# A change to a kernel

A Trainium2 kernel in Tile. Each change is traced through the code before it is run; then its result is given, and at the end why.

## The inputs

From the reference program:

~~~python
kernel_name = 'mk_adaln_attn_ffn_d2_seqx_r4_903e4a'
~~~

The reference program's inputs, by name, type and shape:

~~~text
x: float32 [8, 512, 256]
cond_1024: float32 [8, 256]
L0_cond_weight: float32 [1, 256, 256, 1]
L0_attn_adj_rows: int32 [32768]
L0_attn_adj_cols: int32 [32768]
L0_attn_adj_vals: float32 [32768]
L0_attn_wq: float32 [256, 64]
L0_attn_wk: float32 [256, 64]
L0_attn_wv_w: float32 [256, 256]
L0_attn_wv_b: float32 [256]
L0_attn_qkv_w: float32 [256, 1536]
L0_attn_out_w: float32 [512, 256]
L0_attn_out_b: float32 [256]
L0_attn_conv_w: float32 [8, 1, 33, 1]
L0_cond2_Wx: float32 [256, 1024]
L0_cond2_Wh: float32 [256, 1024]
L0_cond2_b: float32 [1024]
L0_ffn_Wq: float32 [256, 1024]
L0_ffn_bq: float32 [1024]
L0_ffn_Wk: float32 [256, 1024]
L0_ffn_bk: float32 [1024]
L0_ffn_Wv: float32 [256, 1024]
L0_ffn_bv: float32 [1024]
L0_ffn_Wr: float32 [256, 16]
L0_ffn_br: float32 [16]
L0_ffn_Wo: float32 [256, 256]
L0_ffn_bo: float32 [256]
L1_cond_base_up: float32 [256, 256]
L1_cond_base_down: float32 [256, 256]
L1_cond_ln_gamma: float32 [256]
L1_cond_ln_beta: float32 [256]
L1_cond_W1: float32 [256, 256]
L1_cond_bias1: float32 [256]
L1_cond_W2: float32 [256, 8192]
L1_cond_bias2: float32 [8192]
L1_attn_norm_weight: float32 [256]
L1_attn_w_qkv: float32 [3072, 256]
L1_attn_w_out: float32 [256, 1024]
L1_attn_persist_mem: float32 [16, 4, 64]
L1_cond2_Wx: float32 [256, 256]
L1_cond2_Wh: float32 [256, 256]
L1_cond2_b: float32 [256]
L1_ffn_gate_w: float32 [256, 16]
L1_ffn_gate_b: float32 [16]
L1_ffn_shared_wg: float32 [256, 128]
L1_ffn_shared_wu: float32 [256, 128]
L1_ffn_shared_wd: float32 [128, 256]
L1_ffn_experts_wg: float32 [16, 256, 128]
L1_ffn_experts_wu: float32 [16, 256, 128]
L1_ffn_experts_wd: float32 [16, 128, 256]
~~~

## The kernel

This version passes the check below. Parts that the changes do not touch are left out, as marked.

~~~python
from contextlib import ExitStack
import numpy as np
import concourse.bass as bass
import concourse.tile as tile
from concourse import mybir
from concourse.masks import make_causal_mask, make_identity
F32 = mybir.dt.float32
I32 = mybir.dt.int32
U32 = mybir.dt.uint32
AF = mybir.ActivationFunctionType
ALU = mybir.AluOpType
AX = mybir.AxisListType
PSUM = bass.MemoryType.PSUM
DRAM = bass.MemoryType.DRAM
P = 128
B = 8
S = 512
D = 256
# ... lines 19 to 21 left out
class State:
    def __init__(self, tc, inp, es):
        self.tc, self.nc, self.inp = tc, tc.nc, inp
        nc = self.nc
        c = es.enter_context(tc.tile_pool(name="const", bufs=1))
        self.ident = c.tile([P, P], F32, name="ident")
        make_identity(nc, self.ident)
# ... lines 29 to 39 left out
        with tc.tile_pool(name="c_ps", bufs=1, space=PSUM) as ps:
            pt = ps.tile([P, 2, B], F32, name="pt")
            for k in range(2):
                nc.tensor.transpose(pt[:, k, :], self.cond[:, k * P : (k + 1) * P], self.ident[:B, :B])
            nc.vector.tensor_copy(self.condT, pt)
            ph = ps.tile([P, 2, B], F32, name="ph")
            for k in range(2):
                nc.tensor.transpose(ph[:, k, :], condp[:, k * P : (k + 1) * P], self.ident[:B, :B])
            nc.vector.tensor_copy(self.h0T, ph)
    def pool(self, es, name, bufs=1, space=None):
        if space is None:
            return es.enter_context(self.tc.tile_pool(name=name, bufs=bufs))
        return es.enter_context(self.tc.tile_pool(name=name, bufs=bufs, space=space))
def bcast_rows(ap, parts, dims, offset=0):
    return bass.AP(ap.tensor, ap.offset + offset, [[0, parts]] + [list(d) for d in dims])
# ... lines 55 to 58 left out
def nystrom(K, dr, ps, pq, denseT, xgT):
    nc, inp = K.nc, K.inp
    ident, ones = K.ident, K.ones
    mm = nc.tensor.matmul
    H, PR, M = 8, 4, 64
    with ExitStack() as es:
        npool = K.pool(es, "n")
        big = K.pool(es, "n_big", 7)
        sp = K.pool(es, "n_s", 2)
# ... lines 68 to 77 left out
        nc.vector.tensor_reduce(
            pooled.rearrange("p c m -> p (c m)"),
            denseT.rearrange("p c b (m l) -> p (c b m) l", l=8),
            AX.X,
# ... lines 82 to 85 left out
        for dst, base, sc in ((qlT, 0, 1.0 / 64.0), (klT, 512, 1.0 / 8.0)):
            for pr in range(PR):
# ... lines 88 to 90 left out
                nc.scalar.activation(dst[:, pr, :], pl, AF.Copy, scale=sc)
        a2 = big.tile([P, PR, B, M], F32, name="a2", tag="big")
        G2 = PR * B
        st2 = npool.tile([P, PR, B], F32, name="st2")
        for pr in range(PR):
            p2 = ps.tile([P, B, M], F32, name="p2", tag="mm")
            for hh in range(2):
                r = slice(hh * 64, hh * 64 + 64)
                for b in range(B):
                    mm(p2[r, b, :], qlT[r, pr, b * M : (b + 1) * M], klT[r, pr, b * M : (b + 1) * M], start=True, stop=True)
            nc.vector.tensor_reduce(st2[:, pr, :], p2, AX.X, ALU.max)
            nc.vector.tensor_tensor(a2[:, pr], p2, st2[:, pr, :].unsqueeze(2).to_broadcast([P, B, M]), ALU.subtract)
        a2f = a2.rearrange("p r b m -> p (r b) m")
        s2 = npool.tile([P, G2], F32, name="s2")
        nc.scalar.activation(a2f, a2f, AF.Exp)
        nc.vector.tensor_reduce(s2, a2f, AX.X, ALU.add)
        nc.vector.reciprocal(s2, s2)
        nc.vector.tensor_tensor(a2f, a2f, s2.unsqueeze(2).to_broadcast([P, G2, M]), ALU.mult)
        mx = npool.tile([P, 2], F32, name="mx")
        nc.vector.memset(mx, 0.0)
        nc.vector.tensor_reduce(s2, a2f, AX.X, ALU.add)
        nc.vector.tensor_reduce(mx[:, 0:1], s2, AX.X, ALU.max)
# ... lines 113 to 117 left out
        for pr in range(PR):
            pc = pq.tile([2, S], F32, name="pc", tag="pq")
            mm(pc, halves, a2[:, pr].rearrange("p b m -> p (b m)"), start=True, stop=True)
            nc.vector.tensor_reduce(cm[:, pr : pr + 1], pc, AX.X, ALU.max)
        nc.vector.tensor_reduce(mx[0:2, 1:2], cm, AX.X, ALU.max)
        pm = pq.tile([1, 2, P], F32, name="pm", tag="pq")
        for i in range(2):
            nc.tensor.transpose(pm[:, i, :], mx[:, i : i + 1], ident)
        m12 = npool.tile([1, 2], F32, name="m12")
        nc.vector.tensor_reduce(m12, pm, AX.X, ALU.max)
        rsc = npool.tile([1, 1], F32, name="rsc")
        nc.vector.tensor_tensor(rsc, m12[:, 0:1], m12[:, 1:2], ALU.mult)
        nc.vector.reciprocal(rsc, rsc)
# ... lines 131 to 136 left out
        for dst, base, sc in ((qT, 0, 1.0 / 8.0), (kT, 512, 1.0)):
            for pr in range(PR):
# ... lines 139 to 141 left out
                nc.scalar.activation(dst[:, pr, :], pl, AF.Copy, scale=sc)
# ... lines 143 to 149 left out
        for pr in range(PR):
            p3 = ps.tile([P, S], F32, name="p3", tag="mm")
            for hh in range(2):
                r = slice(hh * 64, hh * 64 + 64)
                mm(p3[r, :], qlT[r, pr, 0:M], kT[r, pr, :], start=True, stop=True)
            nm = sp.tile([P, 1], F32, name="nm")
            sm = sp.tile([P, 1], F32, name="sm")
            e3 = sp.tile([P, S], F32, name="e3")
            nc.vector.tensor_reduce(nm, p3, AX.X, ALU.max, negate=True)
            nc.scalar.activation(e3, p3, AF.Exp, bias=nm, accum_out=sm)
            nc.vector.reciprocal(sm, sm)
            pt3 = ps.tile([P, 4, P], F32, name="pt3", tag="mm")
            for c in range(4):
                nc.tensor.transpose(pt3[:, c, :], e3[:, c * P : (c + 1) * P], ident)
# ... lines 164 to 170 left out
            nc.vector.tensor_scalar(kv[:, pr, :], pkv, sm, None, ALU.mult)
        eyes = npool.tile([P, PR, M], F32, name="eyes")
        for hh in range(2):
            r = slice(hh * 64, hh * 64 + 64)
            for pr in range(PR):
                nc.gpsimd.tensor_copy(eyes[r, pr, :], ident[r, r])
# ... lines 177 to 179 left out
        def pairs(lhs, rhs, name):
            po = ps.tile([P, PR, M], F32, name=name, tag="mm")
            for hh in range(2):
                r = slice(hh * 64, hh * 64 + 64)
                for pr in range(PR):
                    mm(po[r, pr, :], lhs[r, pr, :], rhs[r, pr, :], start=True, stop=True)
            return po
        X = npool.tile([P, PR, M], F32, name="X")
        nc.gpsimd.tensor_copy(X, a2[:, :, 0, :])
        pX = pairs(X, eyes, "pX")
# ... lines 190 to 194 left out
        nc.vector.tensor_scalar(ZT, X, rs, None, ALU.mult)
        for it in range(6):
# ... lines 197 to 200 left out
            nc.scalar.copy(YT, pyt)
# ... lines 202 to 211 left out
            nc.scalar.activation(ZT, pzt, AF.Copy, scale=0.25)
# ... lines 213 to 216 left out
        for c in range(4):
            a1 = sp.tile([P, PR, 2, M], F32, name="a1")
            mx1 = sp.tile([P, 2, PR], F32, name="mx1")
            for hh in range(2):
                r = slice(hh * 64, hh * 64 + 64)
# ... lines 222 to 224 left out
                nc.vector.tensor_reduce(mx1[:, hh, :], p1, AX.X, ALU.max)
# ... lines 226 to 228 left out
            nc.scalar.activation(a1f, a1f, AF.Exp)
            nc.vector.tensor_reduce(sm1, a1f, AX.X, ALU.add)
            nc.vector.reciprocal(sm1, sm1)
            nc.gpsimd.tensor_tensor(a1f, a1f, sm1.unsqueeze(2).to_broadcast([P, H, M]), ALU.mult)
            pt1 = ps.tile([P, PR, P], F32, name="pt1", tag="mm")
            for pr in range(PR):
                nc.tensor.transpose(pt1[:, pr, :], a1[:, pr].rearrange("p h m -> p (h m)"), ident)
            nc.scalar.copy(a1T[:, :, c * P : (c + 1) * P], pt1)
        oT = big.tile([P, PR, S], F32, name="oT", tag="big")
        for pr in range(PR):
            po = ps.tile([P, S], F32, name="po", tag="mm")
            for hh in range(2):
                r = slice(hh * 64, hh * 64 + 64)
                mm(po[r, :], W2[r, pr, :], a1T[r, pr, :], start=True, stop=False)
            for hh in range(2):
                r = slice(hh * 64, hh * 64 + 64)
                h = 2 * pr + hh
                for j in range(4):
                    lo, hi = max(0, j * P - 16), min(S, j * P + 144)
                    at = lo - (j * P - 16)
                    mm(po[r, lo:hi], v[:, j, h * 64 : h * 64 + 64], toep[:, h, at : at + hi - lo], start=False, stop=(j == 3))
            nc.scalar.copy(oT[:, pr, :], po)
        for dc in range(2):
            pg = ps.tile([P, S], F32, name="pg", tag="mm")
            for pr in range(PR):
                mm(pg, outw[:, pr, dc * P : (dc + 1) * P], oT[:, pr, :], start=(pr == 0), stop=(pr == PR - 1))
            nc.vector.tensor_scalar(xgT[:, dc, :], pg, K.cols[:, dc : dc + 1], None, ALU.add)
def l0_attention(K):
    nc, tc, inp = K.nc, K.tc, K.inp
    ident, ones, xT = K.ident, K.ones, K.xT
    mm = nc.tensor.matmul
    with ExitStack() as es:
        dp = K.pool(es, "a_d")
        dr = K.pool(es, "a_dram", 1, DRAM)
        ps = K.pool(es, "a_ps", 6, PSUM)
        pq = K.pool(es, "a_pq", 2, PSUM)
# ... lines 265 to 271 left out
        with tc.tile_pool(name="a_wt", bufs=1) as tp, tc.tile_pool(name="a_e", bufs=3) as ep:
            wT = load_kp(nc, tp, inp["weightT"], "wT", 256)
            for b in range(B):
                et = ep.tile([P, 2, 512], F32, name="et")
# ... lines 276 to 278 left out
                for dc in range(2):
                    pt = ps.tile([P, 2, 2, P], F32, name="pt", tag="mm")
                    for k in range(2):
                        for lh in range(2):
                            at = lh * 256 + dc * P
                            nc.tensor.transpose(pt[:, k, lh, :], et[:, k, at : at + P], ident)
                    nc.scalar.copy(
                        xT[:, dc, b, :].rearrange("p (k i lh) -> p k lh i", k=2, lh=2), pt
                    )
                wy = ep.tile([P, 2, 256], F32, name="wy")
                sq = ep.tile([P, 2, 256], F32, name="sq")
# ... lines 290 to 295 left out
                rdn = ep.tile([P, 256], F32, name="rdn")
                nc.scalar.activation(rdn, pss, AF.Sqrt, bias=eps)
                nc.vector.reciprocal(rdn, rdn)
                wn = ep.tile([P, 2, 256], F32, name="wn")
                for k in range(2):
                    nc.gpsimd.tensor_tensor(wn[:, k, :], wy[:, k, :], rdn, ALU.mult)
                for dc in range(2):
                    pd = ps.tile([P, 2, 256], F32, name="pd", tag="mm")
                    for lh in range(2):
                        at = lh * 256 + dc * P
                        for k in range(2):
                            mm(pd[:, lh, :], et[:, k, at : at + P], wn[:, k, :], start=(k == 0), stop=(k == 1))
                    nc.vector.tensor_copy(
                        denseT[:, dc, b, :].rearrange("p (o lh) -> p lh o", lh=2), pd
                    )
        wq = load_kp(nc, dp, inp["wq"], "wq", 64)
# ... lines 312 to 315 left out
        rows = xp.tile([P, NE], I32, name="rows")
        colsi = xp.tile([P, NE], I32, name="colsi")
# ... lines 318 to 320 left out
        half = xp.tile([P, NE], I32, name="half")
# ... lines 322 to 332 left out
        idx = xp.tile([P, NE], I32, name="idx")
# ... lines 334 to 342 left out
        sp = K.pool(es, "a_s", 2)
# ... lines 344 to 347 left out
        for dst, w, sc in ((q0, wq, 1.0 / 8.0), (k0, wk, 1.0)):
# ... lines 349 to 351 left out
            nc.scalar.activation(dst, pl, AF.Copy, scale=sc)
# ... lines 353 to 361 left out
        GR = 32
        for g in range(NE // GR):
            gs = slice(g * GR, (g + 1) * GR)
            for c in range(g * GR, (g + 1) * GR):
                nc.gpsimd.indirect_dma_start(
# ... lines 367 to 369 left out
                    in_offset=bass.IndirectOffsetOnAxis(ap=idx[:, c : c + 1], axis=0),
                )
            con = sp.tile([P, GR], F32, name="con")
            nc.vector.tensor_tensor(con, gath[:, gs], vals[:, gs], ALU.mult)
            ohh = sp.tile([P, GR, 32], F32, name="ohh")
            ohl = sp.tile([P, GR, 16], F32, name="ohl")
            nc.vector.tensor_tensor(ohh, rhi[:, gs].unsqueeze(2).to_broadcast([P, GR, 32]), iota.unsqueeze(1).to_broadcast([P, GR, 32]), ALU.is_equal)
            nc.vector.tensor_tensor(ohl, rlo[:, gs].unsqueeze(2).to_broadcast([P, GR, 16]), iota[:, 0:16].unsqueeze(1).to_broadcast([P, GR, 16]), ALU.is_equal)
# ... lines 378 to 388 left out
        nc.vector.tensor_reduce(nmA, alpha, AX.X, ALU.max, negate=True)
        nc.scalar.activation(alpha, alpha, AF.Exp, bias=nmA, accum_out=smA)
        nc.vector.reciprocal(smA, smA)
        nc.vector.tensor_scalar(alpha, alpha, smA, None, ALU.mult)
        for b in range(B):
# ... lines 394 to 397 left out
            for dc in range(2):
                pv = ps.tile([P, S], F32, name="pv", tag="mm")
                for k in range(2):
                    mm(pv, wvw[:, k, dc * P : (dc + 1) * P], denseT[:, k, b, :], start=(k == 0), stop=(k == 1))
                nc.vector.scalar_tensor_tensor(xl[:, dc, :], pv, K.cols[:, 2 + dc : 3 + dc], alpha, ALU.add, ALU.mult)
            nc.scalar.activation(sw, xl, AF.Sigmoid, scale=-1.0)
# ... lines 404 to 407 left out
            for dc in range(2):
                nc.vector.scalar_tensor_tensor(xT[:, dc, b, :], xl[:, dc, :], 2.0, xT[:, dc, b, :], ALU.mult, ALU.add)
def lstm(K, hT, work):
    nc, inp = K.nc, K.inp
    ident, xT = K.ident, K.xT
    mm = nc.tensor.matmul
# ... lines 414 to 416 left out
    with ExitStack() as es:
        wp = K.pool(es, "l_w")
        sp = K.pool(es, "l_s", 3)
        rp = K.pool(es, "l_r", 2)
        xp = K.pool(es, "l_xw", 2)
        psx = K.pool(es, "l_px", 1, PSUM)
        psg = K.pool(es, "l_pg", 1, PSUM)
        wx = load_kp(nc, wp, inp["lstm_wx"], "wx", 1024)
        wh = load_kp(nc, wp, inp["lstm_wh"], "wh", 1024, eng=nc.scalar)
        bias = wp.tile([P, 1024], F32, name="bias")
        nc.sync.dma_start(out=bias, in_=inp["lstm_b"].partition_broadcast(P))
        for t, f, fg in ((wx, 0.5, None), (bias, 0.5, None), (wh, 0.25, 0.5)):
            t5 = t if t is bias else t.rearrange("p k n -> p (k n)")
# ... lines 430 to 436 left out
        pick = ident.rearrange("p (b t) -> p t b", b=B)
# ... lines 438 to 441 left out
        X = sp.tile([P, 4, 64], F32, name="X", tag="X")
        nc.vector.memset(X[:, 3, :], 0.0)
        def project(t0):
            xw = xp.tile([P, 1024], F32, name="xw", tag="xw")
            px = psx.tile([P, 1024], F32, name="px", tag="px")
            xc = xp.tile([P, 2, P], F32, name="xc", tag="xc")
            for k in range(2):
                nc.gpsimd.tensor_copy(xc[:, k].rearrange("p (b t) -> p b t", b=B), xT[:, k, :, t0 : t0 + XB])
            yield xw
            for n in range(2):
                for k in range(2):
                    mm(px[:, n * 512 : n * 512 + 512], xc[:, k], wx[:, k, n * 512 : n * 512 + 512], start=(k == 0), stop=(k == 1))
                    yield
            for n in range(4):
                c = slice(n * 256, n * 256 + 256)
                nc.vector.tensor_tensor(xw[:, c], px[:, c], bias[:, c], ALU.add)
                yield
# ... lines 459 to 464 left out
        proj = project(0)
        xw = next(proj)
        for _ in proj:
            pass
        proj = iter(())
        nxt = None
        extra = work()
        ring = None
        seed(0, xw)
        for t in range(S):
            if t % RB == 0:
                last = ring
                ring = rp.tile([P, RB, 2, 32], F32, name="ring", tag="ring")
            a, o = pga[t % 2], pgo[t % 2]
            for dst, lo, hi in ((a, 0, 192), (o, 192, 256)):
                for k in range(2):
                    hp = h0[:, k, :] if t == 0 else (ring[:, t % RB - 1, k, 0:B] if t % RB else last[:, RB - 1, k, 0:B])
                    for j in range(4):
                        mm(dst[32 * j : 32 * j + B], hp, wh[:, k, j * 256 + lo : j * 256 + hi], start=False, stop=(k == 1))
            nc.scalar.activation(X[:, 0:3, :], a, AF.Tanh)
            to = sp.tile([P, 64], F32, name="to", tag="to")
            nc.scalar.activation(to, o, AF.Tanh)
            if t + 1 < S:
                if t % XB == 0 and t + XB < S:
                    proj = project(t + XB)
                    nxt = next(proj)
                next(proj, None)
                if t % XB == XB - 1:
                    xw = nxt
                seed(t + 1, xw)
            pr = sp.tile([P, 2, 64], F32, name="pr", tag="pr")
            STT(pr, X[:, 0:2, :], 1.0, X[:, 2:4, :], ALU.add, ALU.mult)
            X = sp.tile([P, 4, 64], F32, name="X", tag="X")
            STT(X[:, 3, :], pr[:, 1, :], 0.5, pr[:, 0, :], ALU.mult, ALU.add)
            th = sp.tile([P, 64], F32, name="th", tag="th")
            nc.scalar.activation(th, X[:, 3, :], AF.Tanh, scale=0.5)
            h = sp.tile([P, 64], F32, name="h", tag="h")
            STT(h, to, 1.0, th, ALU.add, ALU.mult)
            nc.vector.transpose(ring[:, t % RB].rearrange("p k b -> p (k b)"), h)
            if t % RB == RB - 1:
                nc.gpsimd.tensor_scalar(
                    hT[:, :, :, t - RB + 1 : t + 1], ring[:, :, :, 0:B].rearrange("p t k b -> p k b t"), 0.5, None, ALU.mult
                )
# ... lines 508 to 520 stand in the diff
    mm = nc.tensor.matmul
# ... lines 522 to 534 stand in the diff
        nc.sync.dma_start(out=br, in_=inp["moh_br"].partition_broadcast(B))
        hsum = wp.tile([P, 2, B], F32, name="hsum")
        nc.vector.tensor_reduce(hsum, hT, AX.X, ALU.add)
        pl = pj.tile([B, NH], F32, name="pl", tag="pj")
        for k in range(2):
            mm(pl, hsum[:, k, :], wr[:, k, :], start=(k == 0), stop=(k == 1))
        lg = wp.tile([B, NH], F32, name="lg")
        nc.vector.scalar_tensor_tensor(lg, pl, 1.0 / S, br, ALU.mult, ALU.add)
        nm = wp.tile([B, 1], F32, name="nm")
        sm = wp.tile([B, 1], F32, name="sm")
        nc.vector.tensor_reduce(nm, lg, AX.X, ALU.max, negate=True)
        nc.scalar.activation(lg, lg, AF.Exp, bias=nm, accum_out=sm)
        nc.vector.reciprocal(sm, sm)
        nc.vector.tensor_scalar(lg, lg, sm, None, ALU.mult)
        top = wp.tile([B, 8], F32, name="top")
        topi = wp.tile([B, 8], U32, name="topi")
        nc.vector.max(out=top, in_=lg)
        nc.vector.max_index(out=topi, in_max=top, in_values=lg)
        gi = wp.tile([B, 2, NA], F32, name="gi")
        nc.scalar.activation(gi[:, 0, :], top[:, 0:NA], AF.Exp)
        nc.vector.tensor_reduce(sm, gi[:, 0, :], AX.X, ALU.add)
        nc.vector.tensor_scalar(sm, sm, float(NH - NA), None, ALU.add)
        nc.vector.reciprocal(sm, sm)
        nc.vector.tensor_scalar(gi[:, 0, :], gi[:, 0, :], sm, None, ALU.mult)
        nc.vector.tensor_copy(gi[:, 1, :], topi[:, 0:NA])
        gd = wp.tile([B, B, 2, NA], F32, name="gd")
        for b in range(B):
            nc.vector.tensor_scalar(gd[:, b], gi, ident[0:B, b : b + 1], None, ALU.mult)
        pb = pj.tile([P, B, 2, NA], F32, name="pb", tag="pj")
# ... lines 564 to 574 stand in the diff
            r = slice(64 * f, 64 * f + 64)
# ... lines 576 to 592 stand in the diff
                        out=w[:, k, s, :],
                        out_offset=None,
# ... lines 595 to 616 stand in the diff
                    at = (2 * cc + c) * P
# ... lines 618 to 653 stand in the diff
        self.wqkv = wp.tile([P, 2, 3072], F32, name="wqkv")
        self.wout = wp.tile([P, 8, D], F32, name="wout")
        self.down = wp.tile([P, 2, D], F32, name="down")
        self.up = wp.tile([P, 2, D], F32, name="up")
        self.cos = wp.tile([P, S], F32, name="cos")
        self.sin = wp.tile([P, S], F32, name="sin")
        self.pmk = wp.tile([P, 4, 2, 4], F32, name="pmk")
        self.pmkd = wp.tile([P, 4, 2, 16], F32, name="pmkd")
        self.pmo = wp.tile([64, D], F32, name="pmo")
        self.mask = wp.tile([P, 4 + S], F32, name="mask")
        self.wd = K.pool(es, "t_dram", 1, DRAM).tile([B, 8192], F32, name="wd")
def adaptive_weights(K, T):
    nc, inp = K.nc, K.inp
    nc.sync.dma_start(out=T.wqkv, in_=inp["w_qkvT"].rearrange("(k p) n -> p k n", p=P))
    nc.sync.dma_start(out=T.wout, in_=inp["w_outT"].rearrange("(k p) n -> p k n", p=P))
    nc.sync.dma_start(out=T.down, in_=inp["base_down"].rearrange("(k p) n -> p k n", p=P))
    nc.sync.dma_start(out=T.up, in_=inp["base_upT"].rearrange("(k p) n -> p k n", p=P))
    for t, n in ((T.cos, "cos"), (T.sin, "sin"), (T.pmk, "pm_k"), (T.pmkd, "pm_kd")):
        nc.sync.dma_start(out=t, in_=inp[n])
    nc.gpsimd.memset(T.mask[:, 0 : 4 + S - P], 0.0)
    make_causal_mask(nc, T.mask[:, 4 + S - P : 4 + S], NEG)
    yield
    mm = nc.tensor.matmul
    with ExitStack() as es:
        wp = K.pool(es, "d_w")
        sp = K.pool(es, "d_s", 3)
        ps = K.pool(es, "d_ps", 2, PSUM)
        pmv = wp.tile([P, 8, 64], F32, name="pmv")
        nc.sync.dma_start(out=pmv, in_=inp["pm_v"])
        pp = ps.tile([64, D], F32, name="pp", tag="ps")
        for pr in range(8):
            mm(pp, pmv[:, pr, :], T.wout[:, pr, :], start=(pr == 0), stop=(pr == 7))
        nc.vector.tensor_copy(T.pmo, pp)
        w1 = load_kp(nc, wp, inp["ada_w1"], "w1", 256)
        gam = wp.tile([B, D], F32, name="gam")
        bet = wp.tile([B, D], F32, name="bet")
        nc.sync.dma_start(out=gam, in_=inp["ln_gamma"].partition_broadcast(B))
        nc.sync.dma_start(out=bet, in_=inp["ln_beta"].partition_broadcast(B))
        st = wp.tile([B, 2], F32, name="st")
        xm = wp.tile([B, D], F32, name="xm")
        sq = wp.tile([B, D], F32, name="sq")
        eps = wp.tile([B, 1], F32, name="eps")
        nc.vector.memset(eps, 1e-5)
        nc.vector.tensor_reduce(st[:, 0:1], K.cond, AX.X, ALU.add)
        nc.vector.tensor_scalar(st[:, 0:1], st[:, 0:1], 1.0 / D, None, ALU.mult)
        nc.vector.tensor_scalar(xm, K.cond, st[:, 0:1], None, ALU.subtract)
        nc.scalar.activation(sq, xm, AF.Square, accum_out=st[:, 1:2])
        nc.scalar.activation(st[:, 1:2], st[:, 1:2], AF.Sqrt, bias=eps, scale=1.0 / D)
        nc.vector.reciprocal(st[:, 1:2], st[:, 1:2])
# ... lines 703 to 706 left out
        pt = ps.tile([P, 2, B], F32, name="pt", tag="ps")
        for k in range(2):
            nc.tensor.transpose(pt[:, k, :], xm[:, k * P : (k + 1) * P], K.ident[:B, :B])
        nc.vector.tensor_copy(cT, pt)
        hT = wp.tile([P, 2, B], F32, name="hT")
        for m in range(2):
# ... lines 713 to 715 left out
            nc.scalar.activation(hT[:, m, :], ph, AF.Gelu, bias=K.cols[:, 6 + m : 7 + m])
        for n in range(16):
            c = slice(n * S, (n + 1) * S)
# ... lines 719 to 723 left out
            for k in range(2):
                mm(pw, hT[:, k, :], w2[:, k, :], start=(k == 0), stop=(k == 1))
# ... lines 726 to 729 left out
class Attention:
    def __init__(self, K, T, es):
        self.K, self.T, nc = K, T, K.nc
# ... lines 733 to 737 left out
        self.qp = K.pool(es, "t_q", 2)
        self.rp = K.pool(es, "t_r", 3)
        self.mp = K.pool(es, "t_m", 9)
        self.ep = K.pool(es, "t_e", 8)
        self.op = K.pool(es, "t_o", 5)
        self.sp = K.pool(es, "t_s", 4)
        self.pmm = K.pool(es, "t_pm", 2, PSUM)
        self.ptr = K.pool(es, "t_pt", 2, PSUM)
        self.psc = K.pool(es, "t_sc", 4, PSUM)
        self.y, self.hn, self.q, self.k, self.v = {}, {}, {}, {}, {}
        self.sm, self.eT, self.oT, self.pme = {}, {}, {}, {}
    def bank(self, shape, name):
        return self.pmm.tile(shape, F32, name=name, tag="mm")
    def adapt(self, b):
        K, T, nc, mm = self.K, self.T, self.K.nc, self.K.nc.tensor.matmul
# ... lines 753 to 769 left out
        K, nc, mm = self.K, self.K.nc, self.K.nc.tensor.matmul
# ... lines 771 to 777 left out
    def norm(self, b):
        K, nc, mm, y = self.K, self.K.nc, self.K.nc.tensor.matmul, self.y
# ... lines 780 to 785 left out
        nc.scalar.activation(rstd, pn, AF.Sqrt, bias=self.eps, scale=1.0 / D)
        nc.vector.reciprocal(rstd, rstd)
# ... lines 788 to 790 left out
    def rotated(self, b, g, i):
        K, T, nc, mm = self.K, self.T, self.K.nc, self.K.nc.tensor.matmul
        off = 4 * i
        t = self.qp.tile([P, 2, off + S], F32, name="kt" if i else "qt", tag="kt" if i else "qt")
# ... lines 795 to 798 left out
        for h in range(2):
            pp = self.bank([P, S], "pp")
            for k in range(2):
                mm(pp, T.wqkv[:, k, 0 : 2048].rearrange("p (i g h n) -> p i g h n", i=2, g=4, h=2)[:, i, g, h], self.hn[b][:, k, :], start=(k == 0), stop=(k == 1))
            a = self.rp.tile([P, S], F32, name="ra", tag="ra")
            r = self.rp.tile([P, S], F32, name="rr", tag="rr")
            nc.vector.tensor_tensor(a, pp, T.cos, ALU.mult)
            nc.vector.tensor_tensor(r, pp, T.sin, ALU.mult)
            A.append(a)
            R.append(r)
        nc.gpsimd.tensor_tensor(t[:, 0, off : off + S], A[0], R[1], ALU.subtract)
        nc.gpsimd.tensor_tensor(t[:, 1, off : off + S], A[1], R[0], ALU.add)
    def values(self, b, g):
        T, nc, mm = self.T, self.K.nc, self.K.nc.tensor.matmul
        v = self.v[b, g] = self.vp.tile([P, 4, D], F32, name="v", tag="v")
        for cc in range(2):
            pv = self.bank([P, 2, D], "pv")
            for i in range(2):
                at = (2 * cc + i) * P
                for k in range(2):
                    mm(pv[:, i, :], self.hn[b][:, k, at : at + P], T.wqkv[:, k, 2048 + g * D : 2048 + (g + 1) * D], start=(k == 0), stop=(k == 1))
            nc.scalar.copy(v[:, 2 * cc : 2 * cc + 2, :], pv)
    def scores(self, b, g, c):
        T, nc, mm = self.T, self.K.nc, self.K.nc.tensor.matmul
        q, k = self.q[b, g], self.k[b, g]
        n = (c + 1) * P
        w = 4 + n
        at = slice(c * P, n)
        lo = 4 if c == 3 else 0
        pe = [self.psc.tile([P, S], F32, name="pe", tag="pe") for _ in range(4)]
        for h in range(2):
            for a in range(4):
                r = slice(32 * a, 32 * a + 32)
                mm(pe[a][:, 0 : w - lo], q[r, h, at], k[r, h, lo:w], start=(h == 0), stop=(h == 1))
        sm = [self.mp.tile([P, 4 + S], F32, name="sm", tag="sm") for _ in range(4)]
        nm = self.sp.tile([P, 4], F32, name="nm", tag="nm")
        su = self.sp.tile([P, 4], F32, name="su", tag="su")
        if lo:
            pp = self.bank([P, 4, 4], "ppm")
            for h in range(2):
                mm(pp.rearrange("p a m -> p (a m)"), q[:, h, at], T.pmkd[:, g, h], start=(h == 0), stop=(h == 1))
            first = self.sp.tile([P, 4], F32, name="first", tag="first")
            for a in range(4):
                nc.vector.tensor_scalar(sm[a][:, 0:4], pp[:, a, :], -1.0 / 8.0, None, ALU.mult)
            nc.vector.tensor_reduce(first, pp, AX.X, ALU.max)
            nc.vector.tensor_scalar(first, first, -1.0 / 8.0, None, ALU.mult)
        for a in range(4):
            nc.vector.tensor_tensor_reduce(
                out=sm[a][:, lo:w], in0=pe[a][:, 0 : w - lo], in1=T.mask[:, S - n + lo : 4 + S], scale=-1.0 / 8.0,
                scalar=first[:, a : a + 1] if lo else 3.0e38, op0=ALU.add, op1=ALU.min, accum_out=nm[:, a : a + 1],
            )
            nc.scalar.activation(sm[a][:, 0:w], sm[a][:, 0:w], AF.Exp, bias=nm[:, a : a + 1], scale=-1.0, accum_out=su[:, a : a + 1])
        rc = self.sp.tile([P, 4], F32, name="rc", tag="rc")
        for a2 in range(2):
            nc.vector.reciprocal(rc[:, 2 * a2 : 2 * a2 + 2], su[:, 2 * a2 : 2 * a2 + 2])
            for a in (2 * a2, 2 * a2 + 1):
                nc.vector.tensor_scalar(sm[a][:, 0:w], sm[a][:, 0:w], rc[:, a : a + 1], None, ALU.mult)
        if g == 0:
            self.pme[b, c] = self.sp.tile([P, 16, 4], F32, name="pme", tag=f"pme{c}", bufs=2)
        for a in range(4):
            nc.gpsimd.tensor_copy(self.pme[b, c][:, 4 * g + a, :], sm[a][:, 0:4])
        self.sm[b, g, c] = sm
    def transposes(self, b, g, c):
        K, nc = self.K, self.K.nc
        sm = self.sm.pop((b, g, c))
        eT = self.eT[b, g, c] = []
        for a in range(4):
            pt = self.ptr.tile([P, 4, P], F32, name="pt", tag="pt")
            for j in range(c + 1):
                nc.tensor.transpose(pt[:, j, :], sm[a][:, 4 + j * P : 4 + (j + 1) * P], K.ident)
            t = self.ep.tile([P, 4, P], F32, name="eT", tag="eT")
            (nc.scalar.copy if a == 3 else nc.vector.tensor_copy)(t[:, 0 : c + 1, :], pt[:, 0 : c + 1, :])
            eT.append(t)
    def average(self, b, g, c):
        nc, mm = self.K.nc, self.K.nc.tensor.matmul
        eT, v = self.eT.pop((b, g, c)), self.v[b, g]
        if c == 0:
            self.oT[b, g] = self.op.tile([P, 2, S], F32, name="oT", tag="oT")
        po = self.bank([P, 2, P], "po")
        for pr in range(2):
            for j in range(c + 1):
                for f in range(2):
                    a = 2 * pr + f
                    mm(po[64 * f : 64 * f + 64, pr, :], v[:, j, 64 * a : 64 * a + 64], eT[a][:, j, :], start=(j == 0), stop=(j == c))
        nc.scalar.copy(self.oT[b, g][:, :, c * P : (c + 1) * P], po)
    def output(self, b, dc):
        K, T, nc, mm = self.K, self.T, self.K.nc, self.K.nc.tensor.matmul
        if dc == 0:
            pt = self.bank([64, 4, P], "ptm")
            for c in range(4):
                nc.tensor.transpose(pt[:, c, :], self.pme.pop((b, c)).rearrange("p h m -> p (h m)"), K.ident)
            self.eM = self.yp.tile([64, S], F32, name="eM")
            nc.vector.tensor_copy(self.eM, pt.rearrange("p c q -> p (c q)"))
        o = slice(dc * P, dc * P + P)
        px = self.bank([P, S], "px")
        for g in range(4):
            for pr in range(2):
                mm(px, T.wout[:, 2 * g + pr, o], self.oT[b, g][:, pr, :], start=(g == 0 and pr == 0), stop=False)
        mm(px, T.pmo[:, o], self.eM, start=False, stop=True)
        nc.vector.tensor_tensor(K.xT[:, dc, b, :], px, K.xT[:, dc, b, :], ALU.add)
def l1_attention(K, T):
    with ExitStack() as es:
# ... lines 901 to 906 left out
        A.values(0, 0)
        units = [(b, g, c) for b in range(B) for g in range(4) for c in range(4)]
        for n in range(len(units) + 2):
            if n < len(units):
                b, g, c = units[n]
                A.scores(b, g, c)
                nb, ng = (b, g + 1) if g < 3 else (b + 1, 0)
                if nb < B:
                    if c == 0:
                        A.rotated(nb, ng, 1)
                    elif c == 1:
                        A.rotated(nb, ng, 0)
                    elif c == 2:
                        A.values(nb, ng)
                if c == 3 and g < 3 and b + 1 < B:
                    (A.adapt, A.residual, A.norm)[g](b + 1)
            if 0 < n <= len(units):
                A.transposes(*units[n - 1])
            if n > 1:
                A.average(*units[n - 2])
                b, g, c = units[n - 2]
                if b and g == 0 and c < 2:
                    A.output(b - 1, c)
        for dc in range(2):
            A.output(B - 1, dc)
# ... lines 932 to 935 left out
def rnn_project(K, M, t0):
    nc, mm = K.nc, K.nc.tensor.matmul
# ... lines 938 to 941 left out
    px = M.psx.tile([P, D], F32, name="px", tag="px")
    for k in range(2):
        mm(px, xc[:, k], M.wx[:, k, :], start=(k == 0), stop=(k == 1))
        yield
    M.nxt = M.xp.tile([P, D], F32, name="xw", tag="xw")
    nc.vector.tensor_tensor(M.nxt, px, M.rbias, ALU.add)
    yield
def rnn_seed(K, M, t):
    pick = K.ident.rearrange("p (b t) -> p t b", b=B)
# ... lines 951 to 953 left out
    nc, mm = K.nc, K.nc.tensor.matmul
    at = t % RB
# ... lines 956 to 983 left out
def moe_block(K, M, t0):
    nc = K.nc
    mm = nc.tensor.matmul
# ... lines 987 to 989 left out
    pr = M.pgu.tile([P, 4, NE], F32, name="pr", tag="gu")
# ... lines 991 to 1008 left out
    nc.vector.reciprocal(rs, rs)
# ... lines 1010 to 1017 left out
    for e in (NE, *range(NE)):
        ph = []
        for w in (M.wg, M.wu):
# ... lines 1021 to 1023 left out
            ph.append(p_)
# ... lines 1025 to 1029 left out
        for cc in range(2):
            pd = M.pd.tile([P, 2, D], F32, name="pd", tag="pd")
            for i in range(2):
                c = slice((2 * cc + i) * P, (2 * cc + i + 1) * P)
                mm(pd[:, i, :], a[:, c], M.wd[:, e, :], start=True, stop=(e != NE))
                if e == NE:
                    for k in range(2):
                        mm(pd[:, i, :].rearrange("p (j k r) -> p k j r", j=4, k=2)[:, k], hx[:, k, c], K.ident, start=False, stop=(k == 1))
# ... lines 1038 to 1047 left out
def rnn_moe(K, out):
    nc, inp = K.nc, K.inp
    with ExitStack() as es:
        wp = K.pool(es, "m_w")
# ... lines 1052 to 1073 left out
        M.sp = K.pool(es, "m_s", 3)
# ... lines 1075 to 1077 left out
        M.psx = K.pool(es, "m_px", 1, PSUM)
        psg = K.pool(es, "m_pg", 1, PSUM)
# ... lines 1080 to 1083 left out
        for _ in rnn_project(K, M, 0):
# ... lines 1085 to 1087 left out
        M.pgu = K.pool(es, "m_gu", 3, PSUM)
        M.pd = K.pool(es, "m_pd", 2, PSUM)
        work = iter(())
        for t0 in range(0, S, TB):
# ... lines 1092 to 1095 left out
            for _ in work:
# ... lines 1097 to 1099 left out
        for _ in work:
            pass
NAMES = [
    "x", "cond", "cond_p", "cols", "weightT", "qkv_w", "out_w", "wq", "wk", "wv_w", "conv", "rows", "cols_i", "vals",
# ... lines 1104 to 1109 left out
def two_layers_kernel(tc, *args):
    inp, out = dict(zip(NAMES, args)), args[-1]
    with ExitStack() as es:
        K = State(tc, inp, es)
        l0_attention(K)
        with ExitStack() as e1:
            T = Layer1(K, e1)
            with tc.tile_pool(name="hT", bufs=1) as hp:
                hT = hp.tile([P, 2, B, S], F32, name="hT")
                lstm(K, hT, lambda: adaptive_weights(K, T))
                routed_heads(K, hT)
# ... lines 1121 to 1128 left out
def lay_out(i):
    i = {k: np.asarray(v) for k, v in i.items()}
    F = FEATURES
# ... lines 1132 to 1151 left out
    for pr in range(8):
# ... lines 1153 to 1157 left out
    return dict(
# ... lines 1159 to 1173 left out
        wq=i["L0_attn_wq"][F],
# ... lines 1175 to 1209 left out
def kernel(**inputs):
# ... lines 1211 to 1215 left out
    for name in NAMES:
        a = np.ascontiguousarray(laid[name])
        arrays[f"in_{name}_dram"] = a
        args.append(nc.dram_tensor(f"in_{name}_dram", a.shape, mybir.dt.from_np(a.dtype), kind="ExternalInput").ap())
    args.append(nc.dram_tensor("out_0_dram", (B, S, D), F32, kind="ExternalOutput").ap())
# ... lines 1221 to 1224 left out
~~~

## The check

Each version is built for the chip and then run in the instruction-level simulator with its race detector on. The run must end, and the outputs must be finite and agree with the reference within bounds. A version can fail by a data race, a semaphore race, a deadlock, NaN or inf, wrong values, a read of memory that it has not written, or a refusal by the build. The simulator fills memory that was never written with NaN and refuses most reads of bytes that still belong to an earlier tile. Tile gives a tile its slot at its first write; tiles of one tag take their slots in the order in which the code first writes them, while other ready work may be reordered; a deadlock over slots is found when the kernel is built. The race detector takes semaphore waits and drains, with what follows from them, as order. Queue order serves between TensorE's matmuls and transposes, except in the row-tile case below; on another engine it does not order a compute instruction's write after an earlier compute instruction's read, whatever the distance. It also counts as data races, when nothing orders them, two engines on one PSUM bank and 32-partition quadrant, reads included; two matmuls from different row tiles of one tiling mode into one bank and quadrant; and two Pool instructions in which different Q7 cores both read or both write the same 16 partitions, the cores being counted from each operand's start partition. A wait on an engine's compute instruction covers its earlier compute instructions. Most reads of SBUF or PSUM bytes last written under another tensor's name are refused, padding included.

## Change 1, to the kernel above

~~~diff
--- before.py
+++ after.py
@@ -508,13 +508,6 @@
                 next(extra, None)
         for _ in extra:
             pass
-def inv_diag(K, sp, sums, name):
-    nc = K.nc
-    rc = sp.tile([P, 1], F32, name=name + "_r", tag="rc")
-    nc.vector.reciprocal(rc, sums)
-    dg = sp.tile([P, P], F32, name=name + "_d", tag="dg")
-    nc.gpsimd.tensor_scalar(dg, K.ident, rc, None, ALU.mult)
-    return dg
 def routed_heads(K, hT):
     nc, inp = K.nc, K.inp
     ident, ones, xT = K.ident, K.ones, K.xT
@@ -522,13 +515,14 @@
     NH, NA = 16, 4
     with ExitStack() as es:
         wp = K.pool(es, "f_w")
-        gp = K.pool(es, "f_g", 3)
+        gp = K.pool(es, "f_g", 2)
         qp = K.pool(es, "f_q", 2)
+        mp = K.pool(es, "f_m", 9)
+        ep = K.pool(es, "f_e", 8)
         sp = K.pool(es, "f_s", 4)
         pj = K.pool(es, "f_pj", 2, PSUM)
-        psc = K.pool(es, "f_sc", 3, PSUM)
+        psc = K.pool(es, "f_sc", 4, PSUM)
         ptr = K.pool(es, "f_tr", 2, PSUM)
-        pso = K.pool(es, "f_o", 1, PSUM)
         wo = load_kp(nc, wp, inp["moh_wo"], "wo", 256)
         wr = load_kp(nc, wp, inp["moh_wr"], "wr", NH)
         br = wp.tile([B, NH], F32, name="br")
@@ -564,11 +558,12 @@
         mm(pb.rearrange("p b i n -> p (b i n)"), ones[0:B, :], gd.rearrange("p b i n -> p (b i n)"), start=True, stop=True)
         gb = wp.tile([P, B, 2, NA], F32, name="gb")
         nc.vector.tensor_copy(gb, pb)
-        g2 = wp.tile([P, B, NA], F32, name="g2")
-        ng2 = wp.tile([P, B, NA], F32, name="ng2")
-        nc.vector.tensor_tensor(g2, gb[:, :, 0, :], gb[:, :, 0, :], ALU.mult)
-        nc.vector.tensor_scalar(ng2, g2, -1.0 / 8.0, None, ALU.mult)
-        nc.vector.tensor_scalar(g2, g2, 1.0 / 8.0, None, ALU.mult)
+        gs = wp.tile([P, B, 2], F32, name="gs")
+        for a in range(NA):
+            r = slice(32 * a, 32 * a + 32)
+            nc.vector.tensor_copy(gs[r], gb[r, :, :, a])
+        gq = wp.tile([P, B], F32, name="gq")
+        nc.vector.scalar_tensor_tensor(gq, gs[:, :, 0], 1.0 / 8.0, gs[:, :, 0], ALU.mult, ALU.mult)
         gh = wp.tile([P, B, 2, 2], F32, name="gh")
         g4 = gb.rearrange("p b i (r f) -> p b i r f", f=2)
         for f in range(2):
@@ -576,17 +571,24 @@
             nc.vector.tensor_copy(gh[r], g4[r, :, :, :, f])
         pcol = wp.tile([P, 2], F32, name="pcol")
         nc.gpsimd.iota(pcol, [[P, 2]], base=0, channel_multiplier=1, allow_small_or_imprecise_dtypes=True)
-        pmod = wp.tile([P, 1], F32, name="pmod")
-        nc.vector.tensor_copy(pmod[0:64], pcol[0:64, 0:1])
-        nc.vector.tensor_scalar(pmod[64:128], pcol[64:128, 0:1], -64.0, None, ALU.add)
+        pmod = wp.tile([P, 2], F32, name="pmod")
+        for a in range(4):
+            r = slice(32 * a, 32 * a + 32)
+            nc.vector.tensor_scalar(pmod[r, 0:1], pcol[r, 0:1], -64.0 * (a // 2), None, ALU.add)
+            nc.vector.tensor_scalar(pmod[r, 1:2], pcol[r, 0:1], -32.0 * a, None, ALU.add)
         wof = wp.tile([P, B, 2, NA], I32, name="wof")
         for k in range(2):
             nc.vector.tensor_scalar(wof[:, :, k, :], gb[:, :, 1, :], float(D), pcol[:, k : k + 1], ALU.mult, ALU.add)
-        bof = wp.tile([P, B, 2], I32, name="bof")
-        nc.vector.tensor_scalar(bof, gh[:, :, 1, :], 64.0, pmod, ALU.mult, ALU.add)
-        for b in range(B):
+        bof = wp.tile([P, B, 4], I32, name="bof")
+        nc.vector.tensor_scalar(bof[:, :, 0], gs[:, :, 1], 64.0, pmod[:, 1:2], ALU.mult, ALU.add)
+        pm32 = wp.tile([P, 1], F32, name="pm32")
+        nc.vector.tensor_scalar(pm32, pmod[:, 1:2], 32.0, None, ALU.add)
+        nc.vector.tensor_scalar(bof[:, :, 1], gs[:, :, 1], 64.0, pm32, ALU.mult, ALU.add)
+        nc.vector.tensor_scalar(bof[:, :, 2:4], gh[:, :, 1, :], 64.0, pmod[:, 0:1], ALU.mult, ALU.add)
+        W, Q, V, SM, ET, OT = {}, {}, {}, {}, {}, {}
+        def gather(b):
             w = gp.tile([P, 2, NA, 192], F32, name="w", tag="w")
-            bs = gp.tile([P, 2, 3], F32, name="bs", tag="bs")
+            bs = gp.tile([P, 4, 3], F32, name="bs", tag="bs")
             for k in range(2):
                 for s in range(NA):
                     nc.gpsimd.indirect_dma_start(
@@ -595,22 +597,42 @@
                         in_=inp["moh_w"],
                         in_offset=bass.IndirectOffsetOnAxis(ap=wof[:, b, k, s : s + 1], axis=0),
                     )
-            for pr in range(2):
+            for i in range(4):
                 nc.gpsimd.indirect_dma_start(
-                    out=bs[:, pr, :],
+                    out=bs[:, i, :],
                     out_offset=None,
                     in_=inp["moh_b"],
-                    in_offset=bass.IndirectOffsetOnAxis(ap=bof[:, b, pr : pr + 1], axis=0),
+                    in_offset=bass.IndirectOffsetOnAxis(ap=bof[:, b, i : i + 1], axis=0),
                 )
-            qk = qp.tile([P, 2, 2, S], F32, name="qk", tag="qk")
-            for pr in range(2):
+            W[b] = w, bs
+        def prepare(b):
+            w, bs = W[b]
+            wr_ = gp.tile([P, 2, 2, 2, P], F32, name="wq", tag="wq")
+            for k in range(2):
                 for i in range(2):
-                    pp = pj.tile([P, S], F32, name="pp", tag="pj")
-                    for f in range(2):
-                        for k in range(2):
-                            mm(pp[64 * f : 64 * f + 64, :], w[:, k, 2 * pr + f, 64 * i : 64 * i + 64], hT[:, k, b, :], start=(k == 0), stop=(k == 1))
-                    nc.scalar.activation(qk[:, pr, i, :], pp, AF.Identity, bias=bs[:, pr, i : i + 1])
-            v = qp.tile([P, 4, NA, 64], F32, name="v", tag="v")
+                    nc.gpsimd.tensor_copy(
+                        wr_[:, k, i].rearrange("p h (s r) -> p h s r", s=NA),
+                        w[:, k, :, 64 * i : 64 * i + 64].rearrange("p s (h r) -> p h s r", h=2),
+                    )
+            bg = gp.tile([P, 4], F32, name="bg", tag="bg")
+            nc.vector.tensor_scalar(bg[:, 0:2], bs[:, 0:2, 0], gq[:, b : b + 1], None, ALU.mult)
+            nc.vector.tensor_tensor(bg[:, 2:4], bs[:, 2:4, 2], gh[:, b, 0, :], ALU.mult)
+            W[b] = w, bs, wr_, bg
+        def project(b, i):
+            w, bs, wr_, bg = W[b]
+            if i == 0:
+                Q[b] = qp.tile([P, 2, 2, S], F32, name="qk", tag="qk")
+            for h in range(2):
+                pp = pj.tile([P, S], F32, name="pp", tag="pj")
+                for k in range(2):
+                    mm(pp, wr_[:, k, i, h], hT[:, k, b, :], start=(k == 0), stop=(k == 1))
+                if i == 0:
+                    nc.scalar.activation(Q[b][:, i, h, :], pp, AF.Identity, bias=bg[:, h : h + 1], scale=gq[:, b : b + 1])
+                else:
+                    nc.scalar.activation(Q[b][:, i, h, :], pp, AF.Identity, bias=bs[:, h, 1:2])
+        def values(b):
+            w = W[b][0]
+            v = V[b] = qp.tile([P, 4, NA, 64], F32, name="v", tag="v")
             for cc in range(2):
                 pv = pj.tile([P, 2, NA, 64], F32, name="pv", tag="pj")
                 for c in range(2):
@@ -618,36 +640,78 @@
                     for k in range(2):
                         mm(pv[:, c], hT[:, k, b, at : at + P], w[:, k, :, 128:192], start=(k == 0), stop=(k == 1))
                 nc.vector.tensor_copy(v[:, 2 * cc : 2 * cc + 2], pv)
-            oT = qp.tile([P, 2, S], F32, name="oT", tag="oT")
+        def scores(b, c):
+            pe = [psc.tile([P, S], F32, name="pe", tag="pe") for _ in range(NA)]
+            for h in range(2):
+                for a in range(NA):
+                    r = slice(32 * a, 32 * a + 32)
+                    mm(pe[a], Q[b][r, 0, h, c * P : (c + 1) * P], Q[b][r, 1, h, :], start=(h == 0), stop=(h == 1))
+            nm = sp.tile([P, NA], F32, name="nm", tag="nm")
+            su = sp.tile([P, NA], F32, name="su", tag="su")
+            rc = sp.tile([P, NA], F32, name="rc", tag="rc")
+            sm = SM[b, c] = [mp.tile([P, S], F32, name="sm", tag="sm") for _ in range(NA)]
+            for a in range(NA):
+                nc.vector.tensor_reduce(nm[:, a : a + 1], pe[a], AX.X, ALU.max, negate=True)
+                nc.scalar.activation(sm[a], pe[a], AF.Exp, bias=nm[:, a : a + 1], accum_out=su[:, a : a + 1])
+            for a2 in range(2):
+                nc.vector.reciprocal(rc[:, 2 * a2 : 2 * a2 + 2], su[:, 2 * a2 : 2 * a2 + 2])
+                for a in (2 * a2, 2 * a2 + 1):
+                    nc.vector.tensor_scalar(sm[a], sm[a], rc[:, a : a + 1], None, ALU.mult)
+        def transposes(b, c):
+            sm = SM.pop((b, c))
+            ET[b, c] = []
+            for a in range(NA):
+                pt = ptr.tile([P, 4, P], F32, name="pt", tag="pt")
+                for j in range(4):
+                    nc.tensor.transpose(pt[:, j, :], sm[a][:, j * P : (j + 1) * P], ident)
+                t = ep.tile([P, 4, P], F32, name="eT", tag="eT")
+                (nc.scalar.copy if a % 2 else nc.vector.tensor_copy)(t, pt)
+                ET[b, c].append(t)
+        def average(b, c):
+            eT, bg = ET.pop((b, c)), W[b][3]
+            if c == 0:
+                OT[b] = qp.tile([P, 2, S], F32, name="oT", tag="oT")
+            po = pj.tile([P, 2, P], F32, name="po", tag="pj")
             for pr in range(2):
-                po = pso.tile([P, S], F32, name="po", tag="po")
-                for f in range(2):
-                    s = 2 * pr + f
-                    r = slice(64 * f, 64 * f + 64)
-                    eT = qp.tile([P, 4, S], F32, name="eT", tag="eT")
-                    for c in range(4):
-                        pe = psc.tile([P, S], F32, name="pe", tag="pe")
-                        mm(pe, qk[r, pr, 0, c * P : (c + 1) * P], qk[r, pr, 1, :], start=True, stop=True)
-                        mx = sp.tile([P, 1], F32, name="mx", tag="mx")
-                        nb = sp.tile([P, 1], F32, name="nb", tag="nb")
-                        su = sp.tile([P, 1], F32, name="su", tag="su")
-                        e = sp.tile([P, S], F32, name="e", tag="e")
-                        nc.vector.tensor_reduce(mx, pe, AX.X, ALU.max)
-                        nc.vector.tensor_tensor(nb, mx, ng2[:, b, s : s + 1], ALU.mult)
-                        nc.scalar.activation(e, pe, AF.Exp, bias=nb, scale=g2[:, b, s : s + 1], accum_out=su)
-                        dg = inv_diag(K, sp, su, "dg")
-                        pt = ptr.tile([P, 4, P], F32, name="pt", tag="pt")
-                        for n in range(4):
-                            mm(pt[:, n, :], e[:, n * P : (n + 1) * P], dg, start=True, stop=True)
-                        nc.vector.tensor_copy(eT[:, :, c * P : (c + 1) * P], pt)
-                    for n in range(4):
-                        mm(po[r, :], v[:, n, s, :], eT[:, n, :], start=(n == 0), stop=(n == 3))
-                nc.vector.tensor_scalar(oT[:, pr, :], po, bs[:, pr, 2:3], gh[:, b, 0, pr : pr + 1], ALU.add, ALU.mult)
+                for j in range(4):
+                    for f in range(2):
+                        a = 2 * pr + f
+                        mm(po[64 * f : 64 * f + 64, pr, :], V[b][:, j, a, :], eT[a][:, j, :], start=(j == 0), stop=(j == 3))
+            for pr in range(2):
+                nc.scalar.activation(OT[b][:, pr, c * P : (c + 1) * P], po[:, pr, :], AF.Identity, bias=bg[:, 2 + pr : 3 + pr], scale=gh[:, b, 0, pr : pr + 1])
+        def output(b):
             for dc in range(2):
                 px = pj.tile([P, S], F32, name="px", tag="pj")
                 for pr in range(2):
-                    mm(px, wo[:, pr, dc * P : (dc + 1) * P], oT[:, pr, :], start=(pr == 0), stop=(pr == 1))
+                    mm(px, wo[:, pr, dc * P : (dc + 1) * P], OT[b][:, pr, :], start=(pr == 0), stop=(pr == 1))
                 nc.vector.scalar_tensor_tensor(xT[:, dc, b, :], px, K.cols[:, 4 + dc : 5 + dc], xT[:, dc, b, :], ALU.add, ALU.add)
+        gather(0)
+        prepare(0)
+        gather(1)
+        project(0, 0)
+        project(0, 1)
+        values(0)
+        units = [(b, c) for b in range(B) for c in range(4)]
+        for n in range(len(units) + 2):
+            if n < len(units):
+                b, c = units[n]
+                scores(b, c)
+                if b + 1 < B:
+                    if c == 0:
+                        prepare(b + 1)
+                    elif c == 3:
+                        values(b + 1)
+                    else:
+                        project(b + 1, c - 1)
+                if c == 3 and b + 2 < B:
+                    gather(b + 2)
+            if 0 < n <= len(units):
+                transposes(*units[n - 1])
+            if n > 1:
+                b, c = units[n - 2]
+                average(b, c)
+                if c == 3:
+                    output(b)
 class Layer1:
     def __init__(self, K, es):
         wp = K.pool(es, "t_w")
~~~

### Trace

1. The hunks, in diff order.
   - `inv_diag` is removed, along with its tag `dg`.
   - Pools: `gp` goes from 3 to 2 buffers, `mp` (9) and `ep` (8) are new, `psc` goes from 3 to 4 banks, `pso` is removed.
   - `g2` and `ng2` become `gs` [P,B,2] and `gq` [P,B].
   - `pmod` widens to two columns. `bof` widens to four columns per batch. `pm32` is new.
   - The batch loop is split into `gather`, `prepare`, `project`, `values`, `scores`, `transposes`, `average` and `output`. New tiles include `wq` (variable `wr_`) and `bg`. Tag `pj` now also carries `po`.
   - A software pipeline over 32 units (b, c) drives these functions.

2. PSUM count. `f_pj` 2 + `f_sc` 4 + `f_tr` 2 = 8 banks. `pp`, `pe` and `pt` are 2 KiB each, `pv` is 2·4·64·4 = 2 KiB, and `po` is 1 KiB in one bank. The eight banks are exactly used.

3. SBUF count, in bytes per partition.
   - `t_w` as printed: 24576+8192+4·2048+128+512+1024+2064 = 44688.
   - `hT` 32768 and `xT` 32768.
   - `f_g`: 2·(6144+48+4096+16) = 20608. `f_q`: 2·(8192+4096+4096) = 32768. `f_m` 18432, `f_e` 16384, `f_s` 192.
   - Sum: 198608. `f_w` adds about 3.7 KB and the visible constants about 3 KB, giving near 205500 against roughly 212992 usable. Some constants are in omitted lines, but the margin is about 7 KB, so the printed lines show no overflow.

4. Index tiles. For partition 32a+r, `gs[r]` takes gate and head index of slot a. `pmod[:,1]` is p−32a, so `bof[...,0]` is head·64+r and `bof[...,1]` adds 32. `bof[...,2:4]` keeps the old rule with 64·(a//2) subtracted. All three column groups of `bof` are written before `gather` reads them, and `gs`, `gh` and `pmod` are fully covered by the quadrant or half loops. Values agree.

5. Arithmetic. The old score was g²/8·(q·k), with q and k each including bias. The new q is `scale=gq`, `bias=bq*gq`, which equals gq·(Wq x + bq), and k has its plain bias. The output bias was (po + bv)·gate, now po·gate + bv·gate through `bg[:, 2:4]`. Equal. Normalising by `rc` before transposing replaces the diagonal multiply. Equal too.

6. Row tiles in `scores`. Slot a contracts on partitions 32a to 32a+31 and writes only `pe[a]`. Each `pe` is its own bank, so different row tiles never share one. In `average`, the output halves 64f use full-K operands, each half in its own quadrants; for a given half, the groups pr=0 and pr=1 occupy disjoint columns and run one after the other (pr is the outer loop). The start flag of pr=1 clears bits only after pr=0 is finished. Sound.

7. Slots of `mp` and `ep`. At iteration n, `scores` writes four `sm` while the four of n−1 are live, 8 of 9. `transposes(n-1)` writes four `eT` while those of n−2 await `average`, 8 of 8; the next four come after that average in the code. Both advance.

8. Slots of `gp` for tags `w`, `bs` and `wq`. `gather(b+2)` at (b,3) reuses the slots of b; `w(b)` was last read in `values(b)`, at unit (b−1,3) or in the prologue, and `bs(b)` in `project(b,1)`. `prepare(b+1)` at (b,0) reuses `wq(b-1)`, last read in `project(b-1,1)`. All of these readers stand earlier in the code.

9. Does the same hold for tag `bg`? Writers: `prepare(b)`. Readers: `project(b,0)`, through `bias=bg[:, h : h + 1]`, and every `average(b, c)`, through `bias=bg[:, 2 + pr : 3 + pr]`. There are two slots.
   - `bg(0)` is written in the prologue and `bg(1)` at n=0, filling both.
   - n=4 is unit (1,0): `prepare(2)` writes `bg(2)`, which needs the slot of `bg(0)`.
   - `average(*units[n - 2])` at n=4 is (0,2), and at n=5 it is (0,3). Both still read `bg(0)` and both stand after `prepare(2)` in the code.
   
   So the first write of `bg(2)` must wait for `average(0,3)`. Other ready work may be scheduled ahead, so this alone is not yet a cycle; the question is whether `average(0,3)` can go first.

10. Following tag `pj` (two banks) in code order of first writes:
    - n=4: `po` of (0,2). It needs `eT` of (0,2) and `bg(0)`, both available, so it completes.
    - n=5, unit (1,1): `project(2, 0)` comes before the average. Its two `pp` tiles take both banks in turn. Their matmuls read only `wr_` and `hT`, so they can run, but each evacuation is `nc.scalar.activation(Q[b][:, i, h, :], pp, AF.Identity, bias=bg[:, h : h + 1], ...)` with `bg(2)`.
    - After that, `average(0,3)` asks for a `pj` bank for its `po`.
    
    First writes within one tag keep code order, so this `po` comes third, after both `pp`. It needs the first `pp` released.

11. The cycle closes: `po`(0,3) waits for a bank held by `pp` of `project(2,0)`. That `pp` waits for its activation, which waits for `bg(2)`. `bg(2)` waits for the slot of `bg(0)`. That slot waits for the activations of `average(0,3)`, which read `po`(0,3). Freedom to reorder other ready work does not help, since each link is a data dependence, a slot release or the order within a tag. The semaphores that Tile makes cannot break it either.

12. Remaining tiles. `Q[b+1]` at (b,1) reuses `Q(b-1)`, whose scores are finished. `V[b+1]` at (b,3) reuses `V(b-1)`, last read by `average(b-1,3)` at (b,1). `OT(b)` first written at n=4b+2 reuses `OT(b-2)`, whose output is past. None of these adds a fault.

13. Weighing. Space, banks, indices, row tiles and arithmetic hold on the printed lines. The one fault is tag `bg` at depth two, whose life spans from `prepare(b)` to `average(b,3)`, two units past the start of the next batch, together with the two-bank `pj` tag. It is met on every schedule at n=5, when slots are allocated during the build. The forecast is a deadlock found by the build.

Verdict before the run: it deadlocks (chance of passing: 4 in 100).

### Result

The version deadlocked.

~~~text
DeadlockException: Deadlock detected!
Tile bg_22553 (needed by I-22554, InstTensorScalarPtr from kernel.py::618) is waiting for a slot of tag 'bg' (without tag= or offset=, a tile's tag is its name) of pool 'f_g' (bufs=2); all of that tag's slots are held by bg_22113, bg_22222.
Tile bs_23241 (needed by I-23268, InstDMACopy from kernel.py::601) is waiting for a slot of tag 'bs' (without tag= or offset=, a tile's tag is its name) of pool 'f_g' (bufs=2); all of that tag's slots are held by bs_22431, bs_22836.
Tile w_23240 (needed by I-23244, InstDMACopy from kernel.py::594) is waiting for a slot of tag 'w' (without tag= or offset=, a tile's tag is its name) of pool 'f_g' (bufs=2); all of that tag's slots are held by w_22430, w_22835.
Tile po_22673 (needed by I-22674, InstMatmult from kernel.py::679) is waiting for a slot of tag 'pj' of pool 'f_pj' (bufs=2); all of that tag's slots are held by pp_22637, pp_22641.
Tile pt_22755 (needed by I-22756, InstMatmult from kernel.py::666) is waiting for a slot of tag 'pt' (without tag= or offset=, a tile's tag is its name) of pool 'f_tr' (bufs=2); all of that tag's slots are held by pt_22741, pt_22748.
Tile eT_22746 (needed by I-22747, InstTensorCopy from kernel.py::668) is waiting for a slot of tag 'eT' (without tag= or offset=, a tile's tag is its name) of pool 'f_e' (bufs=8); all of that tag's slots are held by eT_22561, eT_22568, eT_22575, eT_22582, eT_22650, eT_22657, eT_22664, eT_22671.
Tile sm_22807 (needed by I-22815, InstActivation from kernel.py::655) is waiting for a slot of tag 'sm' (without tag= or offset=, a tile's tag is its name) of pool 'f_m' (bufs=9); all of that tag's slots are held by sm_22620, sm_22621, sm_22715, sm_22716, sm_22717, sm_22718, sm_22804, sm_22805, sm_22806.
If the tiles on a line above must be live at the same time, raise bufs= for their tag or give some of them another tag.
  line 1285, in kernel: with tile.TileContext(nc) as tc:
~~~

## Trying a fix

Step 9 found this, and step 11 closes the cycle. `bg_22553` needs a slot held by `bg_22113` or `bg_22222`, while `po_22673` waits behind `pp_22637` and `pp_22641`. A third slot for tag `bg` alone supplies the missing lifetime.

~~~diff
--- before.py
+++ after.py
@@ -615,5 +615,5 @@
                         w[:, k, :, 64 * i : 64 * i + 64].rearrange("p s (h r) -> p h s r", h=2),
                     )
-            bg = gp.tile([P, 4], F32, name="bg", tag="bg")
+            bg = gp.tile([P, 4], F32, name="bg", tag="bg", bufs=3)
             nc.vector.tensor_scalar(bg[:, 0:2], bs[:, 0:2, 0], gq[:, b : b + 1], None, ALU.mult)
             nc.vector.tensor_tensor(bg[:, 2:4], bs[:, 2:4, 2], gh[:, b, 0, :], ALU.mult)
~~~

`bg(2)` takes a free slot at n=4, so both `pp` of `project(2, 0)` can be evacuated and `po` gets its bank. `bg(3)` first needs the slot of `bg(0)` at n=8, after its last read at n=5, and later batches repeat that distance. The extra slot costs 16 bytes per partition, 32 with padding. The other tags of the message have their readers earlier in the code; a race or wrong value hidden by the build failure remains the smaller risk. Chance of passing: 90 in 100.

The patched version passed the check.

The run confirms that the build ends and that the patched version passes the check. It was not run on a chip. The patch cures the fault for the check by giving `bg` the slot its life needs. It adds no order and gives up no part of the change, only 32 padded bytes per partition. Another place, not run, is the tile itself: `bg[:, 2:4]` could have a tile of its own with three slots, since `project` reads only `bg[:, 0:2]`.

## Why change 1 failed

First writes of one tag keep code order, and a slot is freed only after its last reader. A writer that stands before the last reader of the slot it needs is therefore safe only if that reader does not wait for the writer, directly or through other data, slots or the order within another tag. The rule comes from the stated behaviour of Tile, and the builder's message bears it out. Before the change there was no `bg`: each batch read its biases straight from `bs`, in a pool of three, and in the code its output stood before the next batch's first write.

On a chip. The build stops while the instructions are being ordered, so no program exists and nothing reaches a chip.

The trace in hindsight. Steps 9 to 11 decided it, and the run of the patched version bears them out. One detail is off: step 13 puts `average(b,3)` "two units past the start of the next batch", but it runs at n=4b+5, in unit (b+1,1), which is one unit past (b+1,0), as steps 9 and 10 place it. The verdict does not rest on that count. Step 3 leaned partly on left-out constants; the patched version, larger by one small `bg` slot, settles the space doubt. Its pass also settles, for the check, the doubts about row tiles, index tiles and arithmetic.

To carry over. When a loop body is split into a software pipeline, count for each tag the lives from first write to the last delayed reader against its buffers, including small bias tiles. Where the writer that needs the slot comes before that reader in code, look for any way in which the reader waits for the writer: by data, or, as here, through a second shared tag such as a PSUM tag.
